# A change to a kernel

A Trainium2 kernel in Tile. Each change is traced through the code before it is run; then its result is given, and at the end why.

## The inputs

From the reference program:

~~~python
kernel_name = 'mk_conv_preact_d2_conv_nchw32_f4a4f8'
def setup_inputs(seed: int = 0):
    np.random.seed(seed)
    _w = jnp.asarray
    def _rec_inputs():
        import jax
        import jax.numpy as jnp
        _gk = jax.random.key(seed)
        x = 0.007807 + 0.1251 * jax.random.normal(jax.random.fold_in(_gk, 1), (32, 32, 128, 128), jnp.float32)
        return x
    x = _rec_inputs()
    def _L0_conv_setup():
        import jax, jax.numpy as jnp
        import numpy as np
        NUM_ITER = 5
        B_S, C, N_C = (32, 32, 128)
        key = jax.random.key(seed)
        X = jax.random.normal(key, (B_S, C, N_C, N_C), dtype=jnp.float32)
        A = jnp.einsum('bcij,bckj->bcik', X, X) / N_C
        A = A + 0.001 * jnp.eye(N_C, dtype=jnp.float32)
        return {'A': A}
    _L0_conv_all = _L0_conv_setup()
    _L0_conv_in = {k: v for k, v in _L0_conv_all.items() if k in ()}
    del _L0_conv_all
    def _L1_conv_setup():
        import jax, jax.numpy as jnp
        import numpy as np
        M1 = 32
        M2 = 32
        key = jax.random.key(seed)
        k1, k2, k3 = jax.random.split(key, 3)
        in_ch, out_ch = (32, 32)
        scale = 1.0 / (in_ch * out_ch)
        x = jax.random.normal(k1, (8, in_ch, 256, 256), dtype=jnp.float32)
        weights1 = scale * jax.random.uniform(k2, (in_ch, out_ch, M1, M2), dtype=jnp.float32)
        weights2 = scale * jax.random.uniform(k3, (in_ch, out_ch, M1, M2), dtype=jnp.float32)
        return {'x': x, 'weights1': weights1, 'weights2': weights2}
    _L1_conv_all = _L1_conv_setup()
    _L1_conv_in = {k: v for k, v in _L1_conv_all.items() if k in ('weights1', 'weights2', )}
    del _L1_conv_all
    return {
        "x": x,
        "L1_conv_weights1": _L1_conv_in["weights1"],
        "L1_conv_weights2": _L1_conv_in["weights2"],
    }
~~~

## The kernel

This version passes the check below.

~~~python
from contextlib import ExitStack
import concourse.bass as bass
import concourse.tile as tile
from concourse import mybir
from concourse.masks import make_identity
from concourse._compat import with_exitstack
F32 = mybir.dt.float32
AF = mybir.ActivationFunctionType
ALU = mybir.AluOpType
AX = mybir.AxisListType
PSUM = bass.MemoryType.PSUM
DRAM = bass.MemoryType.DRAM
P = 128
B = 32
C = 32
G = 16
LANES, LESS = 9, 5
FAR, NEAR = 27 / 9, 25 / 5
GROUPS = (21, 8, 3)
QA = 3 + 12 ** (1 / 3)
QR = 2 * QA - 9
QD = 39 / QA
EYE = 36 / 16
QS = EYE / QD
MS = -QA * QS
FIRST = GROUPS[0] - 1
NB = 8
EPS = 1e-5
K = 64
KK = 16
L = 32
T_FW = slice(0, 64)
T_FH = slice(64, 192)
T_IH = slice(192, 320)
T_IW = slice(320, 576)
T_COLS = 576
@with_exitstack
def conv_preact_kernel(
    ctx: ExitStack,
    tc: tile.TileContext,
    x: bass.AP,
    xt_in: bass.AP,
    wk: bass.AP,
    table: bass.AP,
    out: bass.AP,
):
    nc = tc.nc
    const = ctx.enter_context(tc.tile_pool(name="const", bufs=1))
    dram = ctx.enter_context(tc.tile_pool(name="dram", bufs=1, space=DRAM))
    tab = const.tile([P, T_COLS], F32, name="tab")
    nc.sync.dma_start(out=tab, in_=table)
    ident = const.tile([P, P], F32, name="ident")
    make_identity(nc, ident)
    eye1 = const.tile([P, 1, P], F32, name="eye")
    nc.vector.tensor_scalar_mul(eye1[:, 0, :], ident, EYE)
    eye = eye1.to_broadcast([P, 4, P])
    avg_mean = const.tile([P, P], F32, name="avg_mean")
    nc.vector.memset(avg_mean, -1.0 / 512)
    avg_v = const.tile([P, 1], F32, name="avg_v")
    nc.vector.memset(avg_v, 0.5 / (P * P))
    avg_0 = const.tile([P, 1], F32, name="avg_0")
    nc.vector.memset(avg_0, -P * P / 256)
    mid = [dram.tile([P, C, P], F32, name=f"mid{b}", tag=f"mid{b}") for b in range(B)]
    xs, od = [], []
    for i, n in enumerate(GROUPS):
        few = n <= NB
        shape = [KK // 2, P, n, 64] if few else [KK, P, B, 32]
        xs.append(dram.tile(shape, F32, name=f"xs{i}", tag=f"xs{i}"))
        shape = [KK, 4, 32, 8 * C] if few else [KK, 4, B, L * C]
        od.append(dram.tile(shape, F32, name=f"od{i}", tag=f"od{i}"))
    where = [(i, b) for i, n in enumerate(GROUPS) for b in range(n)]
    stp = ctx.enter_context(tc.tile_pool(name="stp", bufs=3))
    up = ctx.enter_context(tc.tile_pool(name="up", bufs=1))
    sp = ctx.enter_context(tc.tile_pool(name="sp", bufs=1))
    small = ctx.enter_context(tc.tile_pool(name="small", bufs=1))
    phase = ctx.enter_context(ExitStack())
    sets = phase.enter_context(tc.tile_pool(name="sets", bufs=1))
    ps8 = ctx.enter_context(tc.tile_pool(name="ps8", bufs=8, space=PSUM))
    first = ExitStack()
    early = first.enter_context(tc.tile_pool(name="early", bufs=1, side="right"))
    modes = inv = None
    diags, plain = [], []
    def change():
        nonlocal modes, inv, early
        first.close()
        early = None
        modes = ctx.enter_context(tc.tile_pool(name="modes", bufs=1, side="right"))
        inv = ctx.enter_context(tc.tile_pool(name="inv", bufs=1, side="right"))
        for i in range(2):
            diags.append(modes.tile([P, 2048], F32, name=f"diag{i}"))
            plain.append(modes.tile([P, 1024], F32, name=f"plain{i}"))
    tail = False
    def page(name):
        return modes.tile([P, 1024], F32, tag="page", name=name, bufs=3)
    def bank():
        return ps8.tile([P, 4, P], F32, tag="ps", name="ps")
    def root(v, n, tag, f=1.0):
        s0 = small.tile([P, n], F32, tag=f"{tag}_s0", name=f"{tag}_s0")
        nc.scalar.activation(s0, v, AF.Sqrt, scale=1.0 / (f * f))
        q = small.tile([P, n], F32, tag=f"{tag}_q", name=f"{tag}_q")
        nc.vector.reciprocal(q, s0)
        nc.vector.tensor_mul(q, q, v)
        nc.vector.scalar_tensor_tensor(q, q, 1.0 / (f * f), s0, ALU.mult, ALU.add)
        s = small.tile([P, n], F32, tag=f"{tag}_s", name=f"{tag}_s", bufs=3)
        nc.vector.tensor_scalar_mul(s, q, 0.5 * f)
        return s
    def moments(st, tag):
        per = st.shape[1] // G
        f = st.rearrange("p (g c) (e t) -> p g (c e) t", c=per, t=3)
        ms = small.tile([P, G], F32, tag=f"{tag}_ms", name=f"{tag}_ms")
        nc.vector.tensor_reduce(ms, f[:, :, :, 1], AX.X, ALU.add)
        yield
        pm = bank()[:, 0, 0:G]
        nc.tensor.matmul(pm, avg_mean, ms, start=True, stop=True)
        nm = small.tile([P, G], F32, tag=f"{tag}_nm", name=f"{tag}_nm", bufs=2)
        nc.vector.tensor_scalar_mul(nm, pm, 2 / per)
        d = small.tile([P, G, 2 * per], F32, tag=f"{tag}_d", name=f"{tag}_d")
        nc.vector.tensor_tensor(
            d, f[:, :, :, 1], nm[:, :, None].to_broadcast([P, G, 2 * per]), ALU.add
        )
        nc.vector.tensor_mul(d, d, d)
        nc.vector.scalar_tensor_tensor(d, d, 128.0 / per, f[:, :, :, 2], ALU.mult, ALU.add)
        return ms, nm, d
    kept = tc.keep_in_program_order
    def prep(b, made):
        st = small.tile([P, C, 6], F32, tag="a_st", name=f"a_st{b}", bufs=2)
        tiles = []
        def load(i):
            t = stp.tile([P, 4, P], F32, tag="xs", name=f"xs{b}_{i}")
            kept(nc.scalar.dma_start(out=t, in_=xt_in[b, :, 4 * i : 4 * i + 4, :]))
            tiles.append(t)
        for i in range(3):
            load(i)
        yield
        for i in range(C // 4):
            for c in range(4):
                nc.vector.bn_stats(st[:, 4 * i + c, :], tiles[i][:, c, :])
            yield
            if i + 3 < C // 4:
                load(i + 3)
        _, nm, d = yield from moments(st, "a")
        q = small.tile([P, C], F32, tag="a_qs", name=f"a_qs{b}")
        nc.vector.tensor_reduce(
            q, d.rearrange("p g (c e) -> p (g c) e", e=2), AX.X, ALU.add
        )
        yield
        pq = bank()[:, 0, 0:C]
        nc.tensor.matmul(pq, avg_mean, q, start=True, stop=True)
        v = small.tile([P, C + G], F32, tag="a_v", name=f"a_v{b}")
        nc.vector.tensor_scalar_mul(v[:, 0:C], pq, -512 / (P * P))
        yield
        vg = small.tile([P, G], F32, tag="a_vg", name=f"a_vg{b}")
        nc.vector.tensor_reduce(
            vg, v[:, 0:C].rearrange("p (g c) -> p g c", c=2), AX.X, ALU.add
        )
        nc.vector.tensor_scalar(v[:, C:], vg, 0.5, EPS, ALU.mult, ALU.add)
        s = root(v, C + G, "a_r")
        iv = small.tile([P, C + G], F32, tag="a_inv", name=f"a_inv{b}")
        nc.vector.reciprocal(iv, s)
        yield
        sc = small.tile([P, C], F32, tag="a_sc", name=f"a_sc{b}", bufs=2)
        nc.vector.tensor_scalar_mul(sc, iv[:, 0:C], MS / P)
        n = small.tile([P, G, 2], F32, tag="a_n", name=f"a_n{b}")
        nc.vector.tensor_tensor(
            n,
            s[:, 0:C].rearrange("p (g c) -> p g c", c=2),
            iv[:, C:, None].to_broadcast([P, G, 2]),
            ALU.mult,
        )
        nn = small.tile([P, C], F32, tag="a_nn", name=f"a_nn{b}")
        nc.vector.tensor_scalar_mul(
            nn, n.rearrange("p g c -> p (g c)"), P * (1.5 / EYE) ** 2
        )
        sn = root(nn, C, "a_t")
        scr = small.tile([P, C], F32, tag="a_scr", name=f"a_scr{b}", bufs=2)
        nc.vector.tensor_scalar_mul(scr, sc, QR * QS / MS)
        off = small.tile([P, G, 2], F32, tag="a_off", name=f"a_off{b}", bufs=2)
        nc.vector.tensor_tensor(
            off,
            scr.rearrange("p (g c) -> p g c", c=2),
            nm[:, :, None].to_broadcast([P, G, 2]),
            ALU.mult,
        )
        off = off.rearrange("p g c -> p (g c)")
        offm = small.tile([P, C], F32, tag="a_offm", name=f"a_offm{b}", bufs=2)
        nc.vector.tensor_scalar_mul(offm, off, MS / (QR * QS))
        made[b] = (nm, sc, offm, sn, scr, off)
        yield
    rooms = dict(b=(5, 2), xt=(10, 5), x=(4, 3), r=(5, 2), v=(3, 3), w=(3, 2), q=(3, 2), y=(4, 3))
    rooms.update(m=(4, 2), mb=(2, 2), t=(3, 2), y4=(2, 2), turn=(0, 4))
    turns = dict.fromkeys(rooms, 0)
    def four(tag, far):
        n, more = rooms[tag]
        if far:
            turns[tag] += 1
            if turns[tag] % (n + more) >= n:
                return early.tile([P, 4, P], F32, tag=tag + "_early", name=tag, bufs=more)
        return sets.tile([P, 4, P], F32, tag=tag, name=tag, bufs=n)
    def taken(ps, tag, far, f=1.0):
        t = four(tag, far)
        if f == 1.0:
            nc.scalar.copy(t, ps)
        else:
            nc.scalar.mul(t, ps, f)
        return t
    def plus(ps, f, t, tag, far):
        s = four(tag, far)
        nc.vector.scalar_tensor_tensor(s, ps, f, t, ALU.mult, ALU.add)
        return s
    def blocks(t):
        return t.rearrange("p c x -> p (c x)").rearrange("p (a c j) -> p a c j", a=4, c=4)
    def plus_eye(mb, far):
        r = four("r", far)
        if far:
            nc.gpsimd.tensor_tensor(
                blocks(r).rearrange("p a c j -> p c a j"),
                mb.rearrange("p c (a j) -> p c a j", a=4),
                eye.rearrange("p c (a j) -> p c a j", a=4),
                ALU.add,
            )
        else:
            nc.gpsimd.tensor_tensor(r, mb, eye, ALU.add)
        return r
    def products(lhsT, rhs):
        ps = bank()
        for j in range(4):
            nc.tensor.matmul(ps[:, j, :], lhsT[:, j], rhs[:, j], start=True, stop=True)
        return ps
    def transposed(t):
        ps = bank()
        for j in range(4):
            nc.tensor.transpose(ps[:, j, :], t[:, j, :], ident)
        return ps
    def is_far(b):
        return 0 < b < FIRST
    raw = {}
    def fetch(b, g):
        xt, t = four("xt", is_far(b)), four("b", is_far(b))
        kept(nc.scalar.dma_start(out=t, in_=x[b, :, 4 * g : 4 * g + 4, :]))
        kept(nc.scalar.dma_start(out=xt, in_=xt_in[b, :, 4 * g : 4 * g + 4, :]))
        raw[b, g] = xt, t
    norms = []
    def staged(b, g, nm, sc, offm, sn, scr, off):
        m = four("x", is_far(b))
        xt, mb = raw.pop((b, g))
        def on_scalar(t, x, offset, scale, c):
            c = slice(c, c + 1)
            kept(
                nc.scalar.activation(t, x, AF.Identity, bias=offset[:, c], scale=scale[:, c])
            )
        for j in range(4):
            c = 4 * g + j
            if j < 2 or not is_far(b):
                kept(
                    nc.gpsimd.tensor_scalar(
                        m[:, j, :],
                        xt[:, j, :],
                        nm[:, c // 2 : c // 2 + 1],
                        sc[:, c : c + 1],
                        ALU.add,
                        ALU.mult,
                    )
                )
            else:
                on_scalar(m[:, j, :], xt[:, j, :], offm, sc, c)
            on_scalar(mb[:, j, :], mb[:, j, :], off, scr, c)
            yield
        ready.append((xt, m, mb, plus_eye(mb, is_far(b))))
        yield
    def quartic(m, mb, r, far, wide):
        v = plus(products(mb, m), -1 / (QA * QR * QS), m, "v", far)
        if far:
            t = four("turn", far)
            form = "p c (b i) -> p b c i" if wide else "p c (i b) -> p b c i"
            nc.vector.transpose(blocks(t), v.rearrange(form, b=4))
            held = dram.tile([P, 512], F32, name="turn", tag="turn", bufs=8)
            kept(nc.sync.dma_start(out=held, in_=t.rearrange("p c x -> p (c x)")))
            yield from rest
            w = four("w", far)
            wb = blocks(w).rearrange("p a c j -> p a (c j)")
            if wide:
                for b in range(4):
                    rows = slice(32 * b, 32 * b + 32)
                    src = held[:, P * b : P * b + P].rearrange("(a i) x -> i a x", a=4)
                    kept(nc.sync.dma_start(out=wb[rows], in_=src))
            else:
                src = held.rearrange("(a i) (b x) -> (i b) a x", a=4, b=4)
                kept(nc.sync.dma_start(out=wb, in_=src))
            yield from rest
            nc.gpsimd.tensor_tensor(w, w, r, ALU.add)
            w = blocks(w).rearrange("p a c j -> p c a j")
        else:
            yield from rest
            w = plus(transposed(v), 1.0, r, "w", far)
        yield from rest
        q = plus(products(v, w), 1 / (16 * QS * QS), eye, "q", far)
        yield from rest
        return q
    rest = (None, None)
    def newton(g, sn, xt, m, mb, r, far):
        q = yield from quartic(m, mb, r, far, False)
        y = taken(products(q, m), "y", far, 1 / MS)
        yield from rest
        m = taken(products(q, y), "m", far, MS)
        yield from rest
        mb = taken(transposed(m), "mb", far, QR * QS / MS)
        r = plus_eye(mb, far)
        yield from rest
        q = yield from quartic(m, mb, r, far, True)
        pw, py = products(q, m), products(q, y)
        w, y = taken(pw, "t", far, 1 / MS), four("y4", far)
        for j in range(4):
            c = 4 * g + j
            nc.scalar.mul(y[:, j, :], py[:, j, :], sn[:, c : c + 1])
        yield from rest
        t = plus(products(w, q), -0.5 * EYE / 1.5, eye, "t", far)
        yield from rest
        nc.vector.tensor_tensor(xt, products(t, y), xt, ALU.add)
        yield
    folds = {}
    settled = []
    def settle(b, g, st, xt):
        kept(nc.sync.dma_start(out=mid[b][:, 4 * g : 4 * g + 4, :], in_=xt))
        if g % 2 == 0:
            folds[b, g // 2] = sets.tile([P, 8, P], F32, tag="fold", name=f"fold{b}_{g}", bufs=3)
        f = folds[b, g // 2][:, 4 * (g % 2) : 4 * (g % 2) + 4, :]
        for half, op in enumerate((ALU.add, ALU.subtract)):
            nc.gpsimd.tensor_tensor(
                f[:, :, 64 * half : 64 * half + 64], xt[:, :, 0:64], xt[:, :, 64:128], op
            )
        for j in range(2):
            nc.vector.bn_stats(
                st[:, 2 * g + j, :], xt[:, 2 * j : 2 * j + 2, :].rearrange("p c h -> p (c h)")
            )
        settled.append((b, g))
        yield
    def forward(b, q, u):
        fs = [folds.pop((b, 2 * q + i)) for i in range(2)]
        ps = bank()
        out = ps.rearrange("p j x -> p (j x)").rearrange("p (c h) -> p c h", h=64)
        cos, sin = (slice(T_FW.start + 32 * i, T_FW.start + 32 * i + 32) for i in range(2))
        for i in (1, 0):
            rows = slice(64 * i + 32, 64 * i + 64)
            kept(
                nc.tensor.matmul(
                    out[rows, :, 1:64], tab[:, sin], fs[i][:, :, 65:128], start=True, stop=True
                )
            )
            rows = slice(64 * i, 64 * i + 32)
            kept(
                nc.tensor.matmul(out[rows], tab[:, cos], fs[i][:, :, 0:64], start=True, stop=True)
            )
        for i in (1, 0):
            rows = slice(64 * i + 32, 64 * i + 64)
            kept(
                nc.tensor.matmul(
                    out[rows, :, 0], tab[:, cos], fs[i][:, :, 64], start=True, stop=True
                )
            )
        sw = sp.tile([P, 4, P], F32, tag="sp", name="sw", bufs=2)
        nc.scalar.copy(sw, ps)
        yield
        ps = transposed(sw)
        for i in range(2):
            c = 8 * q + 4 * i
            nc.scalar.copy(
                u[:, :, :, c : c + 4].rearrange("h s l c -> h (s l) c"),
                ps[:, :, 64 * i : 64 * i + 64].rearrange("h c m -> h m c"),
            )
        yield
    def spectrum(b, u, st):
        uv = u.rearrange("h s (t e l) c -> h s e t (l c)", e=2, l=4)
        ps = [bank() for _ in range(2)]
        for s in range(2):
            for i in range(2):
                for e in range(2):
                    rows = slice(64 * i, 64 * i + 64)
                    nc.tensor.matmul(
                        ps[i][64 * e : 64 * e + 64, 0:2, :],
                        tab[rows, T_FH.start + s * K : T_FH.start + (s + 1) * K],
                        uv[rows, s, e],
                        start=(s == 0),
                        stop=(s == 1),
                    )
        z = sp.tile([P, 4, P], F32, tag="sp", name="z", bufs=2)
        for i in range(2):
            nc.scalar.copy(
                z.rearrange("p t (l i c) -> p (t l) i c", i=2, c=G)[:, :, i, :],
                ps[i].rearrange("p a x -> p (a x)")[:, 0:256].rearrange("p (m c) -> p m c", c=G),
            )
        yield
        ms, _, d = yield from moments(st, "b")
        yield
        q = small.tile([P, G], F32, tag="b_qs", name=f"b_qs{b}")
        nc.vector.tensor_reduce(q, d, AX.X, ALU.add)
        qr = small.tile([P, 8, G], F32, tag="b_qr", name=f"b_qr{b}")
        nc.vector.tensor_copy(qr, q[:, None, :].to_broadcast([P, 8, G]))
        mr = small.tile([P, 2, G], F32, tag="b_mr", name=f"b_mr{b}")
        nc.vector.tensor_copy(mr, ms[:, None, :].to_broadcast([P, 2, G]))
        yield
        pv = bank()[:, 0, :]
        nc.tensor.matmul(
            pv[:, 0:1], qr.rearrange("p l g -> p (l g)"), avg_v, start=True, stop=True
        )
        nc.tensor.matmul(
            pv[0:C, 1:2], mr.rearrange("p c g -> p (c g)"), avg_0, start=True, stop=True
        )
        v = small.tile([P, 2], F32, tag="b_v", name=f"b_v{b}")
        nc.vector.tensor_scalar(v[:, 0:1], pv[:, 0:1], 1.0, EPS, ALU.mult, ALU.add)
        nc.vector.tensor_copy(v[0:C, 1:2], pv[0:C, 1:2])
        yield
        s = root(v[:, 0:1], 1, "b_r", 256.0)
        r = small.tile([P, 1], F32, tag="b_inv", name=f"b_inv{b}")
        nc.vector.reciprocal(r, s)
        yield
        ps = transposed(z)
        spec = sp.tile([P, 4, P], F32, tag="sp", name=f"spec{b}", bufs=2)
        spec = spec.rearrange("p a x -> p (a x)").rearrange("p (k q t) -> p k q t", q=4, t=8)
        nc.scalar.activation(
            spec.rearrange("p k q t -> p t (k q)"),
            ps.rearrange("p t (e k) -> p (t e) k", e=2),
            AF.Identity,
            scale=r,
        )
        nc.vector.scalar_tensor_tensor(
            spec[0:C, 0, 0, 0:1], v[0:C, 1:2], r[0:C], spec[0:C, 0, 0, 0:1], ALU.mult, ALU.add
        )
        yield
        i, j = where[b]
        kept(
            nc.sync.dma_start(
                out=xs[i][:, :, j, :].rearrange("k p m -> p k m"),
                in_=spec.rearrange("p (k e) q t -> p k (e q t)", e=KK // xs[i].shape[0]),
            )
        )
        yield
    def wide_products(i):
        n = GROUPS[i]
        wts = [t.rearrange("p (l q t o) -> p l q t o", l=4, q=4, t=4) for t in diags]
        xks = [t.rearrange("p (b m) -> p b m", b=B) for t in plain]
        def load(step):
            kk, h = divmod(step, 2)
            for l4 in range(4):
                rows = slice(32 * l4, 32 * l4 + 32)
                kept(nc.sync.dma_start(out=wts[h][rows, l4], in_=wk[kk, rows, h]))
            if not h:
                kept(nc.sync.dma_start(out=xks[kk % 2][:, 0:n, :], in_=xs[i][kk, :, 0:n, :]))
        def store(kk, om):
            kept(
                nc.sync.dma_start(
                    out=od[i][kk].rearrange("q b x -> (q b) x"),
                    in_=om,
                )
            )
        for t in diags + plain:
            nc.gpsimd.memset(t, 0.0)
        load(0)
        load(1)
        done = None
        for step in range(2 * KK):
            yield
            kk, h = divmod(step, 2)
            wt, xk = wts[h], xks[kk % 2]
            if not h:
                om = page(f"om{i}_{kk}")
            pm = bank()
            for t in range(4):
                for q in range(4):
                    nc.tensor.matmul(
                        pm[32 * q : 32 * q + 32, t, :],
                        xk[:, :, 8 * q + 4 * h + t],
                        wt[:, :, q, t, :],
                        start=True,
                        stop=True,
                    )
            nc.scalar.copy(
                om.rearrange("p (o l) -> p o l", l=L)[:, :, 16 * h : 16 * h + 16],
                pm.rearrange("p t (l o) -> p o (t l)", l=4),
            )
            if done and not h:
                store(*done)
            if h:
                done = kk, om
            if step + 2 < 2 * KK:
                load(step + 2)
        store(*done)
        yield
    def small_products(i):
        n = GROUPS[i]
        parts = [slice(32 * q, 32 * q + 4 * n) for q in range(4)] if n < NB else [slice(0, P)]
        size = 4 * n * 64
        xks = [
            t[:, size * j : size * j + size].rearrange("p (b m) -> p b m", m=64)
            for t in diags
            for j in range(2048 // size)
        ]
        wts = [t.rearrange("p (e q t o) -> p e q t o", e=2, q=4, t=4) for t in plain] + late_wts
        def load_weights(kk):
            if kk < 2 or not late:
                kept(nc.sync.dma_start(out=wts[kk % len(wts)], in_=wk[kk]))
        def load_spectra(k2):
            for l4 in range(4):
                rows = slice(32 * l4, 32 * l4 + 32)
                kept(
                    nc.sync.dma_start(
                        out=xks[k2 % len(xks)][rows, n * l4 : n * l4 + n, :],
                        in_=xs[i][k2, rows, 0:n, :],
                    )
                )
        def store(k2, om):
            for rows in parts:
                kept(
                    nc.sync.dma_start(
                        out=od[i][2 * k2 : 2 * k2 + 2].rearrange("e q b x -> (q b) e x")[rows],
                        in_=om.rearrange("p (e x) -> p e x", e=2)[rows],
                    )
                )
        for t in diags:
            nc.gpsimd.memset(t, 0.0)
        for kk in range(2):
            load_weights(kk)
        for k2 in range(len(xks)):
            load_spectra(k2)
        done = None
        for kk in range(KK):
            yield
            k2, e = divmod(kk, 2)
            wt, xk = wts[kk % len(wts)], xks[k2 % len(xks)]
            if not e:
                pm = bank()
            for t in range(8):
                for q in range(4):
                    nc.tensor.matmul(
                        pm[32 * q : 32 * q + 4 * n, 2 * e + t // 4, 32 * (t % 4) : 32 * (t % 4) + 32],
                        xk[:, :, 32 * e + 8 * q + t],
                        wt[:, t // 4, q, t % 4, :],
                        start=True,
                        stop=True,
                    )
            if kk + len(wts) < KK:
                load_weights(kk + len(wts))
            if done and not e:
                store(*done)
            if e:
                om = page(f"om{i}_{k2}")[:, 0:512]
                for j, rows in enumerate(parts):
                    copy = nc.vector.tensor_copy if j % 2 else nc.scalar.copy
                    copy(om[rows], pm.rearrange("p a x -> p (a x)")[rows])
                done = k2, om
                if k2 + len(xks) < KK // 2:
                    load_spectra(k2 + len(xks))
        store(*done)
        yield
    obs = {}
    yts = {}
    def load_products(b):
        if b < B and b not in obs:
            g, n = where[b]
            few = GROUPS[g] <= NB
            ob = page(f"or{b}") if few else inv.tile([P, 1024], F32, tag="ob", name=f"ob{b}", bufs=2)
            if few:
                src, dst = od[g][:, :, n : 4 * GROUPS[g] : GROUPS[g], :].rearrange("k q l x -> (k q) l x"), "p (l x) -> p l x"
            else:
                src, dst = od[g][:, :, n, :].rearrange("k q x -> (k q) x"), "p (l x) -> p (l x)"
            for e in range(2):
                kept(nc.sync.dma_start(out=ob[64 * e : 64 * e + 64].rearrange(dst, l=4), in_=src))
            obs[b] = ob
    def load_input(b, e):
        if b >= B or (b, e) in yts:
            return
        yts[b, e] = []
        for i in range(2):
            o = 16 * e + 8 * i
            turn = len(yts) + i
            if late and turn % 2:
                y = late[0].tile([P, 8, P], F32, tag="yt_late", name=f"yt{b}_{o}", bufs=8)
            else:
                y = inv.tile([P, 8, P], F32, tag="yt", name=f"yt{b}_{o}", bufs=6)
            kept(nc.sync.dma_start(out=y, in_=mid[b][:, o : o + 8, :]))
            yts[b, e].append(y)
    stores = []
    def store():
        while stores:
            b, o, y = stores.pop(0)
            kept((nc.scalar if tail else nc.sync).dma_start(out=out[b, :, o : o + 8, :], in_=y))
    sums = []
    def unfold():
        while sums:
            b, o, y, d = sums.pop(0)
            engine = nc.vector if tail and o % 16 else nc.gpsimd
            for half, op in enumerate((ALU.subtract, ALU.add)):
                yh = y[:, :, 64 * half : 64 * half + 64]
                engine.tensor_tensor(yh, yh, d, op)
            stores.append((b, o, y))
    def inverse(b):
        more = where[b][1] < GROUPS[where[b][0]] - 1
        load_products(b)
        load_input(b, 0)
        yield
        ob = obs[b]
        if GROUPS[where[b][0]] <= NB:
            ob = inv.tile([P, 1024], F32, tag="ob", name=f"ob{b}", bufs=2)
            nc.scalar.copy(
                ob.rearrange("p (o t l) -> p o t l", t=8, l=4),
                obs[b].rearrange("p (l t o) -> p o t l", l=4, t=8),
            )
        ob = ob.rearrange("p (e j m) -> p e j m", e=2, j=4)
        if more:
            load_products(b + 1)
        pg = [bank() for _ in range(2)]
        for j in range(4):
            for e in range(2):
                rows = slice(64 * e, 64 * e + 64)
                nc.tensor.matmul(
                    pg[e][:, j, :], ob[rows, e, j, :], tab[rows, T_IH], start=True, stop=True
                )
        gts = []
        for e in range(2):
            gts.append(inv.tile([P, 4, P], F32, tag="gt", name=f"gt{b}_{e}", bufs=3))
            nc.scalar.copy(gts[e], pg[e])
        unfold()
        yield
        for e in range(2):
            store()
            py = [bank().rearrange("p j x -> p (j x)") for _ in range(4)]
            py = [p.rearrange("p (s c h) -> p s c h", s=2, h=64) for p in py]
            cos, sin = (slice(T_IW.start + P * i, T_IW.start + P * i + P) for i in range(2))
            for s, table, h, g in (
                (0, cos, slice(0, 64), slice(0, 64)),
                (1, sin, slice(1, 64), slice(65, 128)),
                (1, cos, slice(0, 1), slice(64, 65)),
            ):
                for i in range(4):
                    rows = slice(32 * i, 32 * i + 32)
                    nc.tensor.matmul(
                        py[i][:, s, :, h],
                        tab[rows, table],
                        gts[e][rows, :, g],
                        start=True,
                        stop=True,
                    )
            d = page(f"d{b}_{e}").rearrange("p (c h) -> p c h", h=64)
            for i in range(2):
                for j in range(2):
                    n = 2 * (1 - i) + j
                    nc.scalar.copy(d[:, 4 * n : 4 * n + 4, :], py[n][:, 1])
                for j in range(2):
                    y = yts[b, e][i][:, 4 * j : 4 * j + 4, :]
                    y = y.rearrange("p c (s h) -> p c s h", s=2)
                    half = py[2 * i + j][:, 0, :, None, :].to_broadcast([P, 4, 2, 64])
                    nc.vector.tensor_tensor(y, half, y, ALU.add)
                unfold()
                sums.append((b, 16 * e + 8 * i, yts[b, e][i], d[:, 8 * i : 8 * i + 8, :]))
                if not i:
                    yield
            if not e:
                load_input(b, 1)
            elif more:
                load_input(b + 1, 0)
            yield
        if not more:
            unfold()
            yield
            store()
    made = {}
    preps = []
    posts = []
    specs = []
    prods = []
    backs = []
    def step(queue):
        while queue and next(queue[0], queue) is queue:
            queue.pop(0)
    late = []
    late_wts = []
    lanes = [None] * LANES
    due = 0
    todo = [(b, g) for b in range(B) for g in range(C // 4)]
    fetches = list(todo)
    stages = list(todo)
    ready = []
    ended = {}
    def stage():
        b, g = stages.pop(0)
        if g == 0:
            while b not in made:
                step(preps)
            if b + 1 < B:
                preps.append(prep(b + 1, made))
        norms.append(staged(b, g, *made[b]))
        if fetches:
            fetch(*fetches.pop(0))
    def end(b, g, xt):
        if g == 0:
            u = up.tile([P, 2, L, G], F32, tag="u", name=f"u{b}")
            st = small.tile([P, G, 6], F32, tag="b_st", name=f"b_st{b}", bufs=2)
            ended[b] = (u, st)
        u, st = ended[b]
        posts.append(settle(b, g, st, xt))
        if g % 4 == 3:
            posts.append(forward(b, g // 4, u))
        if g == C // 4 - 1:
            posts.append(last(b, u, st))
    def last(b, u, st):
        specs.append(spectrum(b, u, st))
        i, n = where[b]
        if n == GROUPS[i] - 1:
            specs.append(follow(i))
        return
        yield
    def follow(i):
        prods.append((small_products if GROUPS[i] <= NB else wide_products)(i))
        backs.append(finish(prods))
        for b in range(B):
            if where[b][0] == i:
                backs.append(inverse(b))
        yield
    def finish(queue):
        while queue:
            yield
    preps.append(prep(0, made))
    fetch(*fetches.pop(0))
    stage()
    fetch(*fetches.pop(0))
    rounds = 0
    while todo or any(lanes) or posts or specs or prods or backs:
        tail = not todo and not any(lanes)
        if early and len(settled) >= FIRST * (C // 4):
            change()
        if tail and not posts and not late:
            phase.close()
            late.append(ctx.enter_context(tc.tile_pool(name="late", bufs=1)))
            for kk in range(2, KK):
                late_wts.append(late[0].tile([P, 2, 4, 4, C], F32, name=f"wt{kk}_late"))
                nc.gpsimd.dma_start(out=late_wts[-1], in_=wk[kk])
        for i in range(LANES):
            step(norms)
            far = todo and is_far(todo[0][0])
            under_way = [is_far(lane[0]) for lane in lanes if lane]
            room = far or under_way.count(False) + 0.6 * under_way.count(True) < LESS
            if lanes[i] is None and todo and room and rounds >= due:
                due = max(due, rounds - 1) + (FAR if far else NEAR)
                while norms:
                    step(norms)
                b, g = todo.pop(0)
                xt = ready[0][0]
                lanes[i] = (b, g, xt, newton(g, made[b][3], *ready.pop(0), far))
                if stages:
                    stage()
            if lanes[i] is not None:
                b, g, xt, steps = lanes[i]
                if next(steps, lanes) is lanes:
                    lanes[i] = None
                    end(b, g, xt)
            if i == 1:
                step(preps)
            if i == 2 or tail:
                step(specs)
            if i == 3 or tail:
                step(posts)
            if i == 0 and rounds % 3 or tail:
                step(prods)
            if i == 0 and rounds % 2 or tail and not (posts or specs):
                step(backs)
        rounds += 1
def _order():
    import numpy as np
    return np.concatenate([np.arange(65), np.arange(127, 64, -1)])
def _table():
    import numpy as np
    k = np.concatenate([np.arange(32), np.arange(96, 128)]).reshape(4, KK).T.reshape(K)
    n = _order()
    row = 2 * np.pi * (np.outer(n, k) % P) / P
    col = 2 * np.pi * (np.outer(n, np.arange(L)) % P) / P
    t = np.zeros((P, T_COLS))
    t[:, T_FW] = np.concatenate([np.cos(col), np.sin(col)], 1)
    half = np.concatenate([np.cos(row), -np.sin(row)], 1)[0:64]
    half[0] = np.concatenate([k % 2 == 0, k % 2 == 1])
    t[:, T_FH] = np.tile(half, (2, 1))
    half = np.concatenate([np.cos(row)[0:64], np.sin(row)[0:64]])
    half[0], half[64] = k % 2 == 0, -(k % 2)
    t[:, T_IH] = np.tile(half.T, (2, 1))
    t[:, T_IW] = np.tile(np.concatenate([np.cos(col).T, np.sin(col).T], 1) / (P * P), (4, 1))
    return t.astype(np.float32)
_OUT = (B, P, C, P)
def kernel(**inputs):
    import numpy as np
    import concourse.bacc as bacc
    from concourse.bass_utils import run_bass_kernel_spmd
    nc = bacc.Bacc("TRN2", target_bir_lowering=False, num_devices=1)
    order = _order()
    x = np.asarray(inputs["x"])[:, :, order][..., order]
    w = np.stack([np.asarray(inputs[f"L1_conv_weights{i}"]) for i in (1, 2)])
    w = w.reshape(2, G, 2, 2, 4, 4, 2, KK, 2, 4, 4).transpose(7, 10, 2, 1, 8, 0, 6, 9, 3, 5, 4)
    arrays = {
        "in_x": np.ascontiguousarray(x.transpose(0, 2, 1, 3)),
        "in_xt": np.ascontiguousarray(x.transpose(0, 3, 1, 2)),
        "in_wk": np.ascontiguousarray(w).reshape(KK, P, 2, 4, 4, C),
        "in_table": _table(),
    }
    aps = {
        n: nc.dram_tensor(n, a.shape, mybir.dt.from_np(a.dtype), kind="ExternalInput").ap()
        for n, a in arrays.items()
    }
    args = [aps[f"in_{n}"] for n in ("x", "xt", "wk", "table")]
    args.append(nc.dram_tensor("out", _OUT, F32, kind="ExternalOutput").ap())
    with tile.TileContext(nc) as tc:
        conv_preact_kernel(tc, *args)
    r = run_bass_kernel_spmd(nc, [arrays], core_ids=[0])
    out = np.empty((B, C, P, P), np.float32)
    out[:, :, order[:, None], order[None, :]] = r.results[0]["out"].transpose(0, 2, 3, 1)
    return out
~~~

## The check

Each version is built for the chip and then run in the instruction-level simulator with its race detector on. The run must end, and the outputs must be finite and agree with the reference within bounds. A version can fail by a data race, a semaphore race, a deadlock, NaN or inf, wrong values, a read of memory that it has not written, or a refusal by the build. The simulator fills memory that was never written with NaN and refuses most reads of bytes that still belong to an earlier tile. Tile gives a tile its slot at its first write; tiles of one tag take their slots in the order in which the code first writes them, while other ready work may be reordered; a deadlock over slots is found when the kernel is built.

## Change 1, to the kernel above

~~~diff
--- before.py
+++ after.py
@@ -24,6 +24,7 @@
 QS = EYE / QD
 MS = -QA * QS
 FIRST = GROUPS[0] - 1
+MORE = FIRST * 8 + 6
 NB = 8
 EPS = 1e-5
 K = 64
@@ -69,7 +70,7 @@
         shape = [KK, 4, 32, 8 * C] if few else [KK, 4, B, L * C]
         od.append(dram.tile(shape, F32, name=f"od{i}", tag=f"od{i}"))
     where = [(i, b) for i, n in enumerate(GROUPS) for b in range(n)]
-    stp = ctx.enter_context(tc.tile_pool(name="stp", bufs=3))
+    stp = ctx.enter_context(tc.tile_pool(name="stp", bufs=4))
     up = ctx.enter_context(tc.tile_pool(name="up", bufs=1))
     sp = ctx.enter_context(tc.tile_pool(name="sp", bufs=1))
     small = ctx.enter_context(tc.tile_pool(name="small", bufs=1))
@@ -186,31 +187,31 @@
         nc.vector.tensor_scalar_mul(offm, off, MS / (QR * QS))
         made[b] = (nm, sc, offm, sn, scr, off)
         yield
-    rooms = dict(b=(5, 2), xt=(10, 5), x=(4, 3), r=(5, 2), v=(3, 3), w=(3, 2), q=(3, 2), y=(4, 3))
-    rooms.update(m=(4, 2), mb=(2, 2), t=(3, 2), y4=(2, 2), turn=(0, 4))
+    rooms = dict(b=(4, 2), xt=(10, 4), x=(3, 2), r=(5, 2), v=(3, 3), w=(3, 2), q=(4, 2), y=(4, 2))
+    rooms.update(m=(4, 2), mb=(2, 1), t=(3, 2), y4=(2, 2), turn=(0, 4))
     turns = dict.fromkeys(rooms, 0)
-    def four(tag, far):
-        n, more = rooms[tag]
-        if far:
+    def four(tag, more):
+        n, m = rooms[tag]
+        if more:
             turns[tag] += 1
-            if turns[tag] % (n + more) >= n:
-                return early.tile([P, 4, P], F32, tag=tag + "_early", name=tag, bufs=more)
+            if turns[tag] % (n + m) >= n:
+                return early.tile([P, 4, P], F32, tag=tag + "_early", name=tag, bufs=m)
         return sets.tile([P, 4, P], F32, tag=tag, name=tag, bufs=n)
-    def taken(ps, tag, far, f=1.0):
-        t = four(tag, far)
+    def taken(ps, tag, more, f=1.0):
+        t = four(tag, more)
         if f == 1.0:
             nc.scalar.copy(t, ps)
         else:
             nc.scalar.mul(t, ps, f)
         return t
-    def plus(ps, f, t, tag, far):
-        s = four(tag, far)
+    def plus(ps, f, t, tag, more):
+        s = four(tag, more)
         nc.vector.scalar_tensor_tensor(s, ps, f, t, ALU.mult, ALU.add)
         return s
     def blocks(t):
         return t.rearrange("p c x -> p (c x)").rearrange("p (a c j) -> p a c j", a=4, c=4)
-    def plus_eye(mb, far):
-        r = four("r", far)
+    def plus_eye(mb, far, more):
+        r = four("r", more)
         if far:
             nc.gpsimd.tensor_tensor(
                 blocks(r).rearrange("p a c j -> p c a j"),
@@ -233,15 +234,17 @@
         return ps
     def is_far(b):
         return 0 < b < FIRST
+    def has_more(b, g):
+        return b * (C // 4) + g < MORE
     raw = {}
     def fetch(b, g):
-        xt, t = four("xt", is_far(b)), four("b", is_far(b))
+        xt, t = four("xt", has_more(b, g)), four("b", has_more(b, g))
         kept(nc.scalar.dma_start(out=t, in_=x[b, :, 4 * g : 4 * g + 4, :]))
         kept(nc.scalar.dma_start(out=xt, in_=xt_in[b, :, 4 * g : 4 * g + 4, :]))
         raw[b, g] = xt, t
     norms = []
     def staged(b, g, nm, sc, offm, sn, scr, off):
-        m = four("x", is_far(b))
+        m = four("x", has_more(b, g))
         xt, mb = raw.pop((b, g))
         def on_scalar(t, x, offset, scale, c):
             c = slice(c, c + 1)
@@ -265,18 +268,18 @@
                 on_scalar(m[:, j, :], xt[:, j, :], offm, sc, c)
             on_scalar(mb[:, j, :], mb[:, j, :], off, scr, c)
             yield
-        ready.append((xt, m, mb, plus_eye(mb, is_far(b))))
-        yield
-    def quartic(m, mb, r, far, wide):
-        v = plus(products(mb, m), -1 / (QA * QR * QS), m, "v", far)
+        ready.append((xt, m, mb, plus_eye(mb, is_far(b), has_more(b, g))))
+        yield
+    def quartic(m, mb, r, far, more, wide):
+        v = plus(products(mb, m), -1 / (QA * QR * QS), m, "v", more)
         if far:
-            t = four("turn", far)
+            t = four("turn", more)
             form = "p c (b i) -> p b c i" if wide else "p c (i b) -> p b c i"
             nc.vector.transpose(blocks(t), v.rearrange(form, b=4))
             held = dram.tile([P, 512], F32, name="turn", tag="turn", bufs=8)
             kept(nc.sync.dma_start(out=held, in_=t.rearrange("p c x -> p (c x)")))
             yield from rest
-            w = four("w", far)
+            w = four("w", more)
             wb = blocks(w).rearrange("p a c j -> p a (c j)")
             if wide:
                 for b in range(4):
@@ -291,29 +294,29 @@
             w = blocks(w).rearrange("p a c j -> p c a j")
         else:
             yield from rest
-            w = plus(transposed(v), 1.0, r, "w", far)
+            w = plus(transposed(v), 1.0, r, "w", more)
         yield from rest
-        q = plus(products(v, w), 1 / (16 * QS * QS), eye, "q", far)
+        q = plus(products(v, w), 1 / (16 * QS * QS), eye, "q", more)
         yield from rest
         return q
     rest = (None, None)
-    def newton(g, sn, xt, m, mb, r, far):
-        q = yield from quartic(m, mb, r, far, False)
-        y = taken(products(q, m), "y", far, 1 / MS)
+    def newton(g, sn, xt, m, mb, r, far, more):
+        q = yield from quartic(m, mb, r, far, more, False)
+        y = taken(products(q, m), "y", more, 1 / MS)
         yield from rest
-        m = taken(products(q, y), "m", far, MS)
+        m = taken(products(q, y), "m", more, MS)
         yield from rest
-        mb = taken(transposed(m), "mb", far, QR * QS / MS)
-        r = plus_eye(mb, far)
+        mb = taken(transposed(m), "mb", more, QR * QS / MS)
+        r = plus_eye(mb, far, more)
         yield from rest
-        q = yield from quartic(m, mb, r, far, True)
+        q = yield from quartic(m, mb, r, far, more, True)
         pw, py = products(q, m), products(q, y)
-        w, y = taken(pw, "t", far, 1 / MS), four("y4", far)
+        w, y = taken(pw, "t", more, 1 / MS), four("y4", more)
         for j in range(4):
             c = 4 * g + j
             nc.scalar.mul(y[:, j, :], py[:, j, :], sn[:, c : c + 1])
         yield from rest
-        t = plus(products(w, q), -0.5 * EYE / 1.5, eye, "t", far)
+        t = plus(products(w, q), -0.5 * EYE / 1.5, eye, "t", more)
         yield from rest
         nc.vector.tensor_tensor(xt, products(t, y), xt, ALU.add)
         yield
@@ -725,7 +728,7 @@
     rounds = 0
     while todo or any(lanes) or posts or specs or prods or backs:
         tail = not todo and not any(lanes)
-        if early and len(settled) >= FIRST * (C // 4):
+        if early and len(settled) >= MORE:
             change()
         if tail and not posts and not late:
             phase.close()
@@ -744,7 +747,7 @@
                     step(norms)
                 b, g = todo.pop(0)
                 xt = ready[0][0]
-                lanes[i] = (b, g, xt, newton(g, made[b][3], *ready.pop(0), far))
+                lanes[i] = (b, g, xt, newton(g, made[b][3], *ready.pop(0), far, has_more(b, g)))
                 if stages:
                     stage()
             if lanes[i] is not None:
~~~

### Trace

1. The hunks in order.
 - New constant `MORE = FIRST * 8 + 6` = 166.
 - Pool `stp` goes from 3 to 4 buffers of 2 KiB.
 - `rooms`: b (5,2)→(4,2), xt (10,5)→(10,4), x (4,3)→(3,2), q (3,2)→(4,2), y (4,3)→(4,2), mb (2,2)→(2,1).
 - `four`, `taken`, `plus` and `plus_eye` now take `more` to choose between the `sets` and `early` pools.
 - New `has_more(b, g)`; `fetch`, `staged`, `quartic` and `newton` pass it on.
 - `change()` fires at 166 settled items, not 160.
 - The `newton` call gains one argument.
 - No PSUM tag, semaphore, engine or access pattern changes.

2. Python binding. `ready` holds `(xt, m, mb, r)`, so `newton(g, made[b][3], *ready.pop(0), far, has_more(b, g))` fills g, sn, xt, m, mb, r, far, more: eight for eight. `quartic(m, mb, r, far, more, False)` matches its signature. Both `plus_eye` calls carry three arguments. Inside `four`, `n, m = rooms[tag]` keeps `more` a flag. Every operand still reaches the same instruction.

3. Space, in KiB per partition.
 - `sets` before: 5+10+4+5+3+3+3+4+4+2+3+2 = 48 tiles, 96, plus 12 for `fold`. After: 4+10+3+5+3+3+4+4+4+2+3+2 = 47 tiles, 94, plus 12.
 - `stp` rises from 6 to 8, so the left side is unchanged in total.
 - `early` before: 34 tiles, 68. After: 2+4+2+2+3+2+2+2+2+1+2+2+4 = 30 tiles, 60.
 - `modes` (16+8+12 = 36) plus `inv` (8+24+6 = 38) is 74 on the right, unchanged and larger than `early`.
 - `late` needs 14×4+32 = 88, inside the 106 that `sets` vacates.
 The peak does not grow.

4. Can the zero-buffer tag `turn=(0,4)` reach `sets.tile(..., bufs=0)`? It is asked for only when `far`, that is b from 1 to 19, items 8 to 159. All are below 166, so `more` is true and `turns % 4 >= 0` always picks `early`. Closed.

5. Does anything touch `early` after `change()` closes it? Users are items 0 to 165. `change()` needs 166 entries in `settled`, appended by `settle` after `newton` has finished with that item. Are the first 166 settled exactly 0 to 165? Far `newton` yields 8+2+2+2+8+2+2+1 = 27 times; near yields 23. Near item 160 can start three rounds after far 159 and finish before it, but that only swaps two members of the set. Item 166 starts at least 30 rounds after 160, about 33 after 159, when 159 is already done; among near items durations are equal and starts are about five rounds apart. So 165 settles before 166. The last readers of `xt` are in `settle` itself, emitted before `settled.append`.

6. Is `modes` still None when first wanted? `wide_products(0)` is created by `follow(0)`, queued after `last` of b=20, which follows the end of item 167. The 166th settle is item 165, and `change()` runs at the top of the next round. Items 166 and 167 settle rounds later. Both `page` and `inv` exist in time.

7. Slots for far items, where spacing is about 3 rounds and 9 lanes each last 28. With s the launch round:
 - xt: fetched at the launch three items before, last used in `settle` by about s+30. Ring 14: the tile 14 later is fetched at the launch of item i+11, at s+33 or later. Does the loss of one slot bite? No, the last use is emitted first.
 - x: written at about s−3, last read by `products(q, m)` at s+8. Ring 5: the next owner is staged at the launch of i+4, about s+12.
 - b: last read at s in `products(mb, m)`; ring 6 refills at the launch of i+3.
 - y: s+8 to s+20; ring 6 comes round 18 rounds later.
 - mb: s+12 to s+14, with a ring of 3 spanning 9 rounds.
 - q: lives four rounds at two tiles per three rounds, ring 6.

8. Slots for near items after 165, `sets` only, spacing 5.
 - x with 3: written about s−5, last read at s+6. The third later is staged at the launch of i+2, s+10.
 - b with 4: item i+4 is fetched at the launch of i+1, after item i's first step.
 - y: s+6 to s+16, four slots, 20 rounds.
 - mb: two rounds of life, two slots. q: four slots for lives of four rounds.
 - v with 3: lives of four rounds, with the third later tile seven or eight rounds on.

9. The hand-over at item 166.
 - xt turns 164 to 166 give 10, 11, 12 modulo 14, all early, so items 163 to 165 sit there. Item 166 takes the slot of item 153 and is fetched at the launch of 163, about s153+36 against a settle near s153+30.
 - x: turn 166 gives 1 modulo 5; the last `sets` owners are 161, 164, 165. Item 166 replaces 161, read out long before.
 - b: 166 replaces 161, already consumed. y: 166 replaces 161, about 25 rounds old.
 The room rule delays launches of 160 to 164 and thus also delays fetching and staging, which lengthens the xt margin.

10. Could the build still find a slot cycle? In every changed tag the last access of the old tile is emitted before the first write of the new owner. Tiles of a tag are first written in code order, so the earliest unscheduled instruction always has its slot releasable. The `kept` queues follow the same program order. No cycle.

11. `stp` with four buffers: `prep` loads three ahead and reads `tiles[i]` before `load(i + 3)`; the extra slot only relaxes this.

12. Initialisation and data. Items 0 to 7 now may use `early` while running the near path; their tiles are the same `[P, 4, P]` F32 shape, fully written by DMA, copy or add before reading. Far handling still follows `is_far`, so `blocks` ordering of `r` agrees with `w`.

13. Forecast: the riskiest new access is a near item's `early` tile as the pool closes; `if early and len(settled) >= MORE` with the ordering in step 5 closes it. The xt ring at 14 is tight, by a few rounds. No fault was found; a pass is expected.

Verdict before the run: it passes the check (chance of passing: 88 in 100).

### Result

The version passed the check.

## Why change 1 passed

A near version deadlocked:

~~~text
DeadlockException: Deadlock detected!
Tile xt_23641 (needed by I-23644, InstDMACopy from kernel.py::240) is waiting for a slot of tag 'xt' (without tag= or offset=, a tile's tag is its name) of pool 'sets' (bufs=9); all of that tag's slots are held by xt_22070, xt_22188, xt_22324, xt_22645, xt_22872, xt_22996, xt_23192, xt_23326, xt_23478.
If the tiles on a line above must be live at the same time, raise bufs= for their tag or give some of them another tag.
  line 807, in kernel: with tile.TileContext(nc) as tc:
~~~

From that version to this one (the hunks that bear on the fault; 6 others are left out):

~~~diff
--- before.py
+++ after.py
@@ -25,4 +25,5 @@
 MS = -QA * QS
 FIRST = GROUPS[0] - 1
+MORE = FIRST * 8 + 6
 NB = 8
 EPS = 1e-5
@@ -187,16 +188,16 @@
         made[b] = (nm, sc, offm, sn, scr, off)
         yield
-    rooms = dict(b=(4, 2), xt=(9, 5), x=(3, 2), r=(5, 2), v=(4, 2), w=(3, 2), q=(4, 2), y=(4, 2))
+    rooms = dict(b=(4, 2), xt=(10, 4), x=(3, 2), r=(5, 2), v=(3, 3), w=(3, 2), q=(4, 2), y=(4, 2))
     rooms.update(m=(4, 2), mb=(2, 1), t=(3, 2), y4=(2, 2), turn=(0, 4))
     turns = dict.fromkeys(rooms, 0)
-    def four(tag, far):
-        n, more = rooms[tag]
-        if far:
+    def four(tag, more):
+        n, m = rooms[tag]
+        if more:
             turns[tag] += 1
-            if turns[tag] % (n + more) >= n:
-                return early.tile([P, 4, P], F32, tag=tag + "_early", name=tag, bufs=more)
+            if turns[tag] % (n + m) >= n:
+                return early.tile([P, 4, P], F32, tag=tag + "_early", name=tag, bufs=m)
         return sets.tile([P, 4, P], F32, tag=tag, name=tag, bufs=n)
-    def taken(ps, tag, far, f=1.0):
-        t = four(tag, far)
+    def taken(ps, tag, more, f=1.0):
+        t = four(tag, more)
         if f == 1.0:
             nc.scalar.copy(t, ps)
@@ -234,7 +235,9 @@
     def is_far(b):
         return 0 < b < FIRST
+    def has_more(b, g):
+        return b * (C // 4) + g < MORE
     raw = {}
     def fetch(b, g):
-        xt, t = four("xt", is_far(b)), four("b", is_far(b))
+        xt, t = four("xt", has_more(b, g)), four("b", has_more(b, g))
         kept(nc.scalar.dma_start(out=t, in_=x[b, :, 4 * g : 4 * g + 4, :]))
         kept(nc.scalar.dma_start(out=xt, in_=xt_in[b, :, 4 * g : 4 * g + 4, :]))
@@ -726,5 +729,5 @@
     while todo or any(lanes) or posts or specs or prods or backs:
         tail = not todo and not any(lanes)
-        if early and len(settled) >= FIRST * (C // 4):
+        if early and len(settled) >= MORE:
             change()
         if tail and not posts and not late:
~~~

The riskiest point is the `xt` ring, the longest-lived working tile: `fetch` writes it three launches early and `settle` reads it last. `rooms` gives `xt=(10, 4)`: ten slots in `sets`, fourteen with `early`. `has_more` lets items 160 to 165 share that ring. Item 166 then replaces 153, about 36 rounds after 153's launch, with its settle near round 30. Items 167 to 175 likewise replace the item thirteen back, and later ones the item ten back. `len(settled) >= MORE` closes `early` only after those users are settled.

The near version had `xt=(9, 5)`, and with `is_far` every item from 160 lived in `sets` alone. Its message shows the nine: an `xt` copy waits on `sets` with bufs=9, all held. The waiter follows the ninth holder by 163 ids and no gap between holders exceeds 321, so this is likely the near stretch, without the four early items 156 to 159 in between. Item numbers and the waits keeping the nine tiles live are not printed. Whether slot ten or the six extra items alone would suffice is not run.

The rule, from the message and Tile's slot order: a tag needs slots for all of its tiles that must be live at the same time. The `v` split also differs but is not in the message.

On a chip. No chip run of this version is shown, and a pass in the simulator leaves that open.

The trace in hindsight. Step 5 likely decided it, by closing `early` only after its users are settled. Step 5's "at least 30 rounds after 160" does not follow from `due = max(due, rounds - 1) + ...` alone, which gives 29 at least; the `room` rule adds delay, and the order holds. Step 7's "at s+33 or later" holds: nine lanes of 28 rounds put item i+9 at s+28 or later, and the `due` line adds at least five rounds up to item i+11. Step 7's far y span, "s+8 to s+20", and step 8's near one, "s+6 to s+16", are false: `pw, py = products(q, m), products(q, y)` reads y at s+22 and s+18, lives of 14 and 12 rounds that still fit the 18 and 20. Step 9's "The room rule delays launches of 160 to 164" is false for 160: at most eight far lanes count 4.8, below `LESS`. Step 8 lists near rings without `xt`, the very tag that deadlocked next door; only step 9 covers its hand-over, so step 10's "In every changed tag" rests on a count not made for later near items. The pass settles that ten slots suffice there in this build.

To carry over. When slots move between a lasting pool and one that closes, recount the longest-lived tag at the hand-over and again in the stretch that has the lasting pool alone.
